# A change to a kernel

A Trainium2 kernel in raw Bass. Each change is traced through the code before it is run; then its result is given, and at the end why.

## The inputs

The reference program's inputs, by name, type and shape:

~~~text
L0_attn_x: float32 [4, 1024, 256]
L0_attn_wq: float32 [256, 256]
L0_attn_bq: float32 [256]
L0_attn_wk: float32 [256, 256]
L0_attn_bk: float32 [256]
L0_attn_wv: float32 [256, 256]
L0_attn_bv: float32 [256]
L0_attn_wo: float32 [256, 256]
L0_attn_bo: float32 [256]
L0_ffn_sg_w: float32 [512, 256]
L0_ffn_su_w: float32 [512, 256]
L0_ffn_sd_w: float32 [256, 512]
L0_ffn_router_w: float32 [8, 256]
L0_ffn_routing_bias: float32 [8]
L0_ffn_wg: float32 [8, 512, 256]
L0_ffn_wu: float32 [8, 512, 256]
L0_ffn_wd: float32 [8, 256, 512]
L1_attn_Wq: float32 [256, 256]
L1_attn_bq: float32 [256]
L1_attn_Wk: float32 [256, 64]
L1_attn_bk: float32 [64]
L1_attn_Wv: float32 [256, 64]
L1_attn_bv: float32 [64]
L1_attn_Wo: float32 [256, 256]
L1_attn_bo: float32 [256]
L1_ffn_gate_w: float32 [8, 256]
L1_ffn_W1: float32 [8, 384, 256]
L1_ffn_W2: float32 [8, 256, 192]
L1_ffn_Ws1: float32 [768, 256]
L1_ffn_Ws2: float32 [256, 384]
~~~

## The kernel

This version passes the check below. Parts that the changes do not touch are left out, as marked.

~~~python
import concourse.bass as bass
from concourse import mybir
from contextlib import ExitStack, contextmanager
F32 = mybir.dt.float32
F32R = mybir.dt.float32r
BF16 = mybir.dt.bfloat16
I32 = mybir.dt.int32
ALU = mybir.AluOpType
ACT = mybir.ActivationFunctionType
AX = mybir.AxisListType
P = 128
B, N, D = 4, 1024, 256
T = B * N // P
TB = N // P
KD = D // P
# ... lines 16 to 18 left out
NKV, GROUPS = 4, 4
def ge(eng, sem, value):
    if not (isinstance(value, int) and value <= 0):
        eng.wait_ge(sem, value)
def tiles(eng, n, unroll, step):
    for u in range(unroll):
        step(u, u)
    if n > unroll:
        with eng.Fori(1, n // unroll) as k:
            for u in range(unroll):
                step(k * unroll + u, u)
class Core:
    def __init__(self, nc, ctx):
# ... lines 32 to 34 left out
        self.mean_var = ctx.enter_context(nc.sbuf_tensor("mean_var", [P, T, 2], F32))
        self.rstd = ctx.enter_context(nc.sbuf_tensor("rstd", [P, T], F32))
        self.minus_half = ctx.enter_context(nc.sbuf_tensor("minus_half", [P, T], F32))
        self.ident = ctx.enter_context(nc.sbuf_tensor("ident", [P, P], F32))
        Phase.psum = ctx.enter_context(nc.psum_tensor("psum", [P, 8 * 512], F32))
class Phase:
    def __init__(self, nc, name):
        self.nc, self.name, self.ctx, self.next_bank = nc, name, ExitStack(), 0
# ... lines 43 to 46 left out
    def sb(self, name, shape, dt=F32):
        return self.ctx.enter_context(self.nc.sbuf_tensor(f"{self.name}_{name}", shape, dt))
    def ps(self, banks=1):
        first, self.next_bank = self.next_bank, self.next_bank + banks
        return self.psum[:, first * 512:(first + banks) * 512]
    def sem(self, name):
        sem = self.nc.alloc_semaphore(f"{self.name}_{name}")
        self.taken_semaphores.append(sem)
        return sem
# ... lines 56 to 62 left out
    def block(self):
        return self.nc.Block()
def constants(core):
    nc = core.nc
    with Phase(nc, "const") as ph:
        zeroed = ph.sem("zeroed")
        with ph.block() as block:
            @block.gpsimd
            def _(pool):
                nc.gpsimd.memset(core.minus_half[:, :], -0.5)
                nc.gpsimd.memset(core.ident[:, :], 0.0).then_inc(zeroed, 1)
                pool.wait_ge(zeroed, 1)
                nc.gpsimd.affine_select(out=core.ident[:, :], in_=core.ident[:, :], compare_op=ALU.not_equal,
                                        fill=1.0, base=0, pattern=[[-1, P]], channel_multiplier=1).then_inc(zeroed, 1)
                pool.wait_ge(zeroed, 2)
def split_weights(core, name, parts):
    nc = core.nc
    with Phase(nc, name) as ph:
# ... lines 81 to 86 left out
        with ph.block() as block:
            @block.sync
            def _(sp):
                for i, (src, _, _) in enumerate(parts):
                    ge(sp, low_done, i - 1)
                    sp.dma_start(staged(i), src).then_inc(loaded[i % 2], 16)
            @block.scalar
            def _(act):
                for i, (_, high, _) in enumerate(parts):
                    act.wait_ge(loaded[i % 2], 16 * (i // 2 + 1))
                    nc.scalar.activation(high, staged(i), ACT.Copy).then_inc(high_done, 1)
            @block.vector
            def _(dve):
                for i, (_, high, low) in enumerate(parts):
                    dve.wait_ge(high_done, i + 1)
                    nc.vector.tensor_tensor(low, staged(i), high.bitcast(F32), ALU.subtract).then_inc(low_done, 1)
class Stats:
    def __init__(self, ph, name):
# ... lines 105 to 111 left out
    def aggregate(self, dve, at, n, times, mean, factor):
# ... lines 113 to 119 left out
        nc.vector.tensor_scalar(mean, mean, factor, None, ALU.mult).then_inc(self.mean_done, 1)
        nc.vector.scalar_tensor_tensor(out=spread, in0=spread, scalar=0.25, in1=spread, op0=ALU.mult,
                                       op1=ALU.mult).then_inc(self.summed, 1)
# ... lines 123 to 125 left out
    def rstd(self, pool, out, at, n, times, minus_half, eps_added, done):
# ... lines 127 to 129 left out
        nc.gpsimd.tensor_scalar(var, var, EPS, 1.0, ALU.add, ALU.mult).then_inc(eps_added, 1)
# ... lines 131 to 140 left out
            def _(sp):
                for b in range(B):
                    sp.dma_start(core.x[:, b * TB:(b + 1) * TB, :], x_dram[b, :, :, :]).then_inc(x_in[b], 16)
            @block.vector
            def _(dve):
                for b in range(B):
                    dve.wait_ge(x_in[b], 16)
                    for i in range(b * TB, (b + 1) * TB):
                        nc.vector.bn_stats(stats.halves[:, i, :], core.x[:, i, :]).then_inc(x_stats, 1)
                dve.wait_ge(x_stats, T)
                stats.aggregate(dve, 0, T, 0, core.mean_var[:, :, 0], 0.5)
            @block.gpsimd
            def _(pool):
                stats.rstd(pool, core.rstd[:, :], 0, T, 0, core.minus_half[:, :], eps_added, rstd_done)
def residual(core, name, gather=None, project=None, out_dram=None, follow=None):
    nc = core.nc
    G = 4
    NG = T // G
    LAG = 3
    with Phase(nc, name) as ph:
# ... lines 161 to 165 left out
        if gather is not None:
            r, y_rows = gather
            rows = y_rows.rearrange("j p d -> (j p) d")
            got = ph.sb("got", [P, 2, G, 2, D])
            came = [[ph.sem(f"came{j}{t}") for t in range(G)] for j in range(2)]
# ... lines 171 to 184 stand in the diff
        if out_dram is not None:
            stored = ph.sem("stored")
        follower = follow(ph) if follow is not None else None
        STEPS = NG + 2 if follower is None else NG + LAG + 1
        WHOLE = 2
        before_of = {}
        def steps(eng, step):
            if follower is not None:
# ... lines 193 to 203 left out
        with ph.block() as block:
            @block.sync
            def _(sp):
                if project is not None:
                    sp.dma_start(bias[:, :], bias_row).then_inc(bias_in, 16)
# ... lines 209 to 217 left out
            def _(pool):
# ... lines 219 to 222 left out
                for g in range(NG + 2 if follower is None else NG + 3):
                    if gather is not None and g < NG:
                        ge(pool, added, (g - 1) * G)
                        for t in range(G):
                            for c in range(2):
                                pool.indirect_dma_start(
                                    got[:, g % 2, t, c, :], None, rows,
                                    bass.IndirectOffsetOnAxis(ap=r.slots[:, g * G + t, c:c + 1], axis=0))\
                                    .then_inc(came[g % 2][t], 16)
                    if follower is not None and g >= 3:
                        x_stats_of.rstd(pool, core.rstd[:, (g - 3) * G:(g - 2) * G], (g - 3) * G, G, g - 3,
                                        core.minus_half[:, 0:G], x_eps, rstd_x_done)
                    if 2 <= g < NG + 2:
                        y_stats_of.rstd(pool, rstd_y[:, (g - 2) * G:(g - 1) * G], (g - 2) * G, G, g - 2,
                                        core.minus_half[:, 0:G], y_eps, rstd_y_done)
                if out_dram is None and follower is None:
# ... lines 239 to 260 stand in the diff
                    for k in range(KD):
                        for at, wt in ((at_high, wo_high), (at_low, wo_high), (at_high, wo_low)):
# ... lines 263 to 273 stand in the diff
                    act.wait_ge(bias_in, 16)
                    nc.scalar.activation(bias_parts[0][:, :], bias[:, :], ACT.Copy).then_inc(bias_high, 1)
                    act.wait_ge(ones_set, 1)
                    nc.scalar.activation(ones_r[:, :], ones[:, :], ACT.Copy).then_inc(ones_kept, 1)
                def keep(i, j):
                    act.wait_ge(projected, i + 1)
                    nc.scalar.activation(core.y[:, i, :], out_ps[j][:, 0:D], ACT.Copy).then_inc(kept, 1)
                def step(g, j):
                    peeled = isinstance(g, int)
                    following = follower is not None and not (peeled and not LAG <= g < NG + LAG)
                    for t in range(G):
# ... lines 285 to 299 stand in the diff
                            nc.scalar.activation(core.y[:, i, :], core.y[:, i, :], ACT.Identity,
                                                 bias=neg_mean[:, bass.ds(i, 1)]).then_inc(centred, 1)
                        if following:
                            follower.scalar_tile(act, g - LAG, (j - LAG) % 2, t)
                    if following:
                        follower.scalar_rest(act, g - LAG)
                steps(act, step)
            @block.vector
            def _(dve):
                if project is not None:
                    dve.wait_ge(bias_high, 1)
                    nc.vector.tensor_tensor(bias_parts[1][:, :], bias[:, :], bias_parts[0][:, :].bitcast(F32),
                                            ALU.subtract).then_inc(bias_low, 1)
                def add_gathered(g, j, before):
                    for c, done in ((0, first_added), (1, added)):
                        for t in range(G):
                            i = g * G + t
                            if c == 0:
                                dve.wait_ge(came[j][t], before * 32 + 32)
                            else:
                                dve.wait_ge(first_added, i + 1)
                            nc.vector.scalar_tensor_tensor(out=core.y[:, i, :], in0=got[:, j, t, c, :],
                                                           scalar=r.weights[:, i, c:c + 1], in1=core.y[:, i, :],
# ... lines 323 to 329 stand in the diff
                    if gather is not None:
                        dve.wait_ge(added, i + 1)
                    if project is not None:
                        dve.wait_ge(kept, i + 1)
                    nc.vector.bn_stats(y_stats_of.halves[:, i, :], core.y[:, i, :]).then_inc(y_stats, 1)
                def add(i):
                    dve.wait_ge(centred, i + 1)
                    nc.vector.scalar_tensor_tensor(out=core.x[:, i, :], in0=core.y[:, i, :],
                                                   scalar=rstd_y[:, bass.ds(i, 1)], in1=core.x[:, i, :],
                                                   op0=ALU.mult, op1=ALU.add).then_inc(x_ready, 1)
                def x_halves(i):
                    if out_dram is None:
                        dve.wait_ge(x_ready, i + 1)
                        nc.vector.bn_stats(x_stats_of.halves[:, i, :], core.x[:, i, :]).then_inc(x_stats, 1)
                def step(g, j):
                    peeled = isinstance(g, int)
                    before = before_of["k"] if not peeled else g // 2
                    following = follower is not None and not (peeled and not LAG <= g < NG + LAG)
                    forming, counting, adding = (not (peeled and g >= NG), not (peeled and not 1 <= g <= NG),
# ... lines 349 to 362 stand in the diff
                            if t == 0:
                                dve.wait_ge(rstd_y_done, g - 1)
                            add((g - 2) * G + t)
                            if t >= 1:
# ... lines 367 to 372 stand in the diff
                    if adding:
                        x_halves((g - 2) * G + G - 1)
                        if follower is not None:
                            dve.wait_ge(x_stats, (g - 1) * G)
# ... lines 377 to 382 stand in the diff
def linear_attention(core, qkv_high, qkv_low, bias_q_col, bias_kv_row, zero_dram):
    nc = core.nc
    G = 4
    GROUPS_B = TB // G
    with Phase(nc, "la") as ph:
        xhat = [ph.sb(f"xhat{j}", [P, D]) for j in range(2)]
        xt_high = [ph.sb(f"xt_high{h}", [P, KD, G * P], F32R) for h in range(GROUPS_B)]
        xt_low = [ph.sb(f"xt_low{h}", [P, KD, G * P], F32R) for h in range(GROUPS_B)]
# ... lines 391 to 404 left out
        turn_ps = [ph.ps() for j in range(2)]
# ... lines 406 to 411 left out
        s = {n: ph.sem(n) for n in ("bias_in", "ones_set", "zeroed", "zeros_out", "masks", "xhat_done", "turned",
# ... lines 413 to 419 left out
        def slots(eng, slot):
            def turn(b):
                for w in range(TB):
                    slot(b, w)
# ... lines 424 to 428 left out
        with ph.block() as block:
# ... lines 430 to 457 left out
            def _(dve):
# ... lines 459 to 461 left out
                def norm(i, j):
                    ge(dve, s["turned"], i - 1)
                    nc.vector.tensor_scalar(xhat[j][:, :], core.x[:, i, :], core.mean_var[:, i, 0:1],
                                            core.rstd[:, bass.ds(i, 1)], ALU.subtract, ALU.mult)\
                        .then_inc(s["xhat_done"], 1)
# ... lines 467 to 473 left out
                def add_bias(i, j):
                    dve.wait_ge(s["projected"], i + 1)
# ... lines 476 to 579 left out
            def _(pe):
                def turn(i, j):
                    pe.wait_ge(s["xhat_done"], i + 1)
# ... lines 583 to 586 left out
                    last.then_inc(s["turned"], 1)
                def project_kv(i, w):
# ... lines 589 to 597 left out
                    last.then_inc(s["projected"], 1)
# ... lines 599 to 643 left out
class AttentionProjections:
    G = 4
    NG = T // G
    def __init__(self, core, ph, w_high, w_low, bias_col, q_dram, k_dram, v_all):
        self.core, self.nc = core, core.nc
        self.w_high, self.w_low, self.bias_col = w_high, w_low, bias_col
        self.q_dram, self.k_dram, self.v_all = q_dram, k_dram, v_all
        G = self.G
        self.xhat = [ph.sb(f"xhat{j}", [P, D]) for j in range(2)]
        self.xt_high = [ph.sb(f"xt_high{j}", [P, KD, G * P], F32R) for j in range(2)]
        self.xt_low = [ph.sb(f"xt_low{j}", [P, KD, G * P], F32R) for j in range(2)]
        self.lin = [ph.sb(f"lin{m}", [P, G * P]) for m in range(3)]
        self.high = [ph.sb(f"high{m}", [P, G * P], F32R) for m in range(3)]
        self.low = [ph.sb(f"low{m}", [P, G * P], F32R) for m in range(3)]
        self.bias = ph.sb("bias", [P, 3])
        self.turn_ps = [ph.ps() for j in range(2)]
        self.proj_ps = [ph.ps() for m in range(3)]
        self.v_ps = ph.ps()
        self.s = {n: ph.sem(n) for n in ("bias_in", "v_cleared", "xhat_done", "turned", "xt_high", "xt_low",
                                         "projected", "linear", "part_high", "part_low", "stored", "v_turned",
                                         "v_kept")}
    def turned_tile(self, u):
# ... lines 666 to 671 stand in the diff
            sp.wait_ge(s["part_low"], g * 3 + 3)
            cols = bass.ds(g * (G * P), G * P)
            for part, source in ((0, self.high), (1, self.low)):
                for m in range(2):
# ... lines 676 to 678 left out
        tiles(sp, self.NG, 2, lambda g, u: store(g))
        sp.wait_ge(s["stored"], 96 * self.NG)
    def gpsimd_begin(self, pool):
        s, v_all = self.s, self.v_all
        self.nc.gpsimd.memset(v_all[:, :, :, :], 0.0).then_inc(s["v_cleared"], 1)
        pool.wait_ge(s["v_cleared"], 1)
        self.nc.gpsimd.memset(v_all[:, :, :, DH:DH + 1], 1.0).then_inc(s["v_cleared"], 1)
    def vector_norm(self, dve, i, j):
        core, s = self.core, self.s
        ge(dve, s["turned"], i - 1)
        self.nc.vector.tensor_scalar(self.xhat[j][:, :], core.x[:, i, :], core.mean_var[:, i, 0:1],
                                     core.rstd[:, bass.ds(i, 1)], ALU.subtract, ALU.mult).then_inc(s["xhat_done"], 1)
    def vector_tile(self, dve, g, j, u):
# ... lines 692 to 697 left out
        dve.wait_ge(s["xt_high"], i + 1)
        part = slice(u * P, (u + 1) * P)
        self.nc.vector.tensor_tensor(self.xt_low[j][:, :, part], self.turned_tile(u),
                                     self.xt_high[j][:, :, part].bitcast(F32), ALU.subtract).then_inc(s["xt_low"], 1)
    def vector_rest(self, dve, g):
        s, G, nc = self.s, self.G, self.nc
# ... lines 704 to 706 left out
        for m in range(3):
            dve.wait_ge(s["part_high"], g * 3 + (m + 1))
            nc.vector.tensor_tensor(self.low[m][:, :], self.lin[m][:, :], self.high[m][:, :].bitcast(F32),
                                    ALU.subtract).then_inc(s["part_low"], 1)
# ... lines 711 to 714 left out
    def scalar_tile(self, act, g, j, u):
        s, i = self.s, g * self.G + u
        if u == 0:
            ge(act, s["projected"], g * 3 - 3)
        act.wait_ge(s["turned"], i + 1)
        self.nc.scalar.activation(self.xt_high[j][:, :, u * P:(u + 1) * P], self.turned_tile(u), ACT.Copy)\
            .then_inc(s["xt_high"], 1)
    def scalar_rest(self, act, g):
# ... lines 723 to 728 left out
        for m in range(3):
            act.wait_ge(s["projected"], g * 3 + (m + 1))
# ... lines 731 to 733 left out
            nc.scalar.activation(self.high[m][:, :], self.lin[m][:, :], ACT.Copy).then_inc(s["part_high"], 1)
    def tensor_all(self, pe):
        core, nc, s, G = self.core, self.nc, self.s, self.G
        def group(g, j):
            for u in range(G):
                i = g * G + u
                pe.wait_ge(s["xhat_done"], i + 1)
# ... lines 741 to 744 left out
                last.then_inc(s["turned"], 1)
            pe.wait_ge(s["xt_low"], g * G + G)
            for m in range(3):
# ... lines 748 to 755 left out
                last.then_inc(s["projected"], 1)
# ... lines 757 to 763 left out
def softmax_attention(core, q_dram, k_dram, v_all, negmax_dram, o_dram):
# ... lines 765 to 769 left out
    STEPS = NKV * KT
    MAXES = HEADS * QT
    KV_MAXES = GROUPS * QT
    AHEAD = 4
    HALF = HEADS // 2
    with Phase(nc, "sa") as ph:
# ... lines 776 to 798 left out
        def maxima_beside(step):
            at = (step + AHEAD) % (STEPS // 2)
# ... lines 801 to 806 left out
        with ph.block() as block:
# ... lines 808 to 1008 left out
            def _(dve):
# ... lines 1010 to 1013 left out
                def maxima_parts(b, h, half):
                    before = b * 4 + (h * 2 + half)
# ... lines 1016 to 1059 left out
def attention_normalised(core, o_dram):
    nc = core.nc
    U = 2 * B
    with Phase(nc, "an") as ph:
        o_in = [ph.sb(f"o_in{j}", [P, 512]) for j in range(NKV)]
        recip = [ph.sb(f"recip{j}", [P, 4, GROUPS]) for j in range(NKV)]
        turn_ps = [ph.ps() for j in range(NKV)]
        loaded = [ph.sem(f"loaded{j}") for j in range(NKV)]
        s = {n: ph.sem(n) for n in ("turned", "recip_done", "done")}
        with ph.block() as block:
            @block.sync
            def _(sp):
                def unit(u, _):
                    for kv in range(NKV):
                        ge(sp, s["turned"], u * NKV + (kv - NKV + 1))
                        sp.dma_start(o_in[kv][:, :], o_dram[u, kv, :, :]).then_inc(loaded[kv], 16)
                tiles(sp, U, 1, unit)
# ... lines 1077 to 1088 left out
            def _(dve):
                def unit(u, _):
                    for kv in range(NKV):
                        dve.wait_ge(s["turned"], u * NKV + (kv + 1))
                        ps = turn_ps[kv][:, :].rearrange("p (q g c) -> p q g c", q=4, g=GROUPS)
# ... lines 1094 to 1102 left out
F16 = mybir.dt.float16
E = 8
SLOT_TILES = 2 * T + E
W_SCALE = 64.0
# ... lines 1107 to 1119 left out
            def _(sp):
                for i, (src, _, _) in enumerate(parts):
                    ge(sp, low_done, i - 1)
                    sp.dma_start(staged(i), src).then_inc(loaded[i % 2], 16)
            @block.scalar
            def _(act):
                for i, (_, high, _) in enumerate(parts):
                    act.wait_ge(loaded[i % 2], 16 * (i // 2 + 1))
                    nc.scalar.activation(high, staged(i), ACT.Copy, scale=W_SCALE).then_inc(high_done, 1)
            @block.vector
            def _(dve):
                for i, (_, high, low) in enumerate(parts):
                    dve.wait_ge(high_done, i + 1)
                    nc.vector.scalar_tensor_tensor(out=low, in0=staged(i), scalar=W_SCALE, in1=high,
                                                   op0=ALU.mult, op1=ALU.subtract).then_inc(low_done, 1)
class Weights:
    def __init__(self, ph, n, F):
        self.n, self.F, self.KF = n, F, -(-F // P)
        self.up = [ph.sb(f"up_{x}", [P, n, KD, 2 * F], F16) for x in ("high", "low")]
        self.down = [ph.sb(f"down_{x}", [P, n, self.KF, D], F16) for x in ("high", "low")]
# ... lines 1140 to 1154 left out
    def part(self, half, e, u):
        if u < 2:
            return self.up[half][:, bass.ds(e, 1), u, :].rearrange("p e f -> p (e f)")
        at = slice(0, self.KF // 2) if u == 2 else slice(self.KF // 2, self.KF)
        return self.down[half][0:self.part_shape(u)[0], bass.ds(e, 1), at, :].rearrange("p e k d -> p (e k d)")
    def parts(self, up_dram, down_dram):
        F = self.F
# ... lines 1162 to 1173 left out
def shared_expert(core, name, w, x_rows, slots_of, w_next, next_dram):
    nc = core.nc
    F, KF = w.F, w.KF
# ... lines 1177 to 1181 left out
    with Phase(nc, name) as ph:
        x_in = [ph.sb(f"x_in{j}", [P, D]) for j in range(2)]
        xt = [[ph.sb(f"xt_{x}{j}", [P, KD, P], F16) for x in ("high", "low")] for j in range(2)]
        gate = [ph.sb(f"gate{j}", [P, KF * P]) for j in range(2)]
        hidden = [ph.sb(f"hidden{j}", [P, KF * P]) for j in range(2)]
        ht = [[ph.sb(f"ht_{x}{j}", [P, KF * P], F16) for x in ("high", "low")] for j in range(2)]
# ... lines 1188 to 1202 left out
        def slots(eng, slot):
            def turn(k):
                for u in range(UNROLL):
                    slot(k, u)
# ... lines 1207 to 1214 left out
        with ph.block() as block:
            @block.sync
            def _(sp):
                for e in range(E):
                    for u in range(UNROLL):
                        ge(sp, next_low, e * UNROLL + u - 1)
                        source = w_next.part_source(*next_dram, e, u)
                        sp.dma_start(staged_part(u).rearrange("p (k f) -> p k f", k=source.shape[1]), source)\
                            .then_inc(staged[u % 2], 16)
# ... lines 1224 to 1235 left out
                def high(i, j):
                    act.wait_ge(s["x_turned"], i + 1)
                    ge(act, s["lined"], i - 1)
                    nc.scalar.activation(xt[j][0][:, :, :], xt_ps[j][:, 0:D].rearrange("p (k t) -> p k t", k=KD),
                                         ACT.Copy).then_inc(s["xt_high"], 1)
# ... lines 1241 to 1266 left out
            def _(dve):
                def norm(i, j, before):
                    ge(dve, s["x_turned"], i - 1)
                    ge(dve, sent[j], before * 32)
                    nc.vector.tensor_scalar(x_in[j][:, :], core.x[:, i, :], core.mean_var[:, i, 0:1],
                                            core.rstd[:, bass.ds(i, 1)], ALU.subtract, ALU.mult)\
                        .then_inc(s["x_ready"], 1)
                def low(i, j):
                    dve.wait_ge(s["xt_high"], i + 1)
                    ge(dve, s["lined"], i - 1)
                    nc.vector.tensor_tensor(xt[j][1][:, :, :], xt_ps[j][:, 0:D].rearrange("p (k t) -> p k t", k=KD),
                                            xt[j][0][:, :, :], ALU.subtract).then_inc(s["xt_low"], 1)
                def multiply(i, j):
# ... lines 1280 to 1322 left out
            def _(pe):
                def turn(i, j):
# ... lines 1325 to 1337 left out
                def up(out, j, column):
                    for f in range(KF):
                        at = column + f * P
# ... lines 1341 to 1363 left out
def routed_experts(core, name, w, x_rows, y_rows, expert_of):
    nc = core.nc
    F, KF = w.F, w.KF
    n = SLOT_TILES
    with Phase(nc, name) as ph:
        x_in = [ph.sb(f"x_in{j}", [P, D]) for j in range(2)]
        xt = [[ph.sb(f"xt_{x}{j}", [P, KD, P], F16) for x in ("high", "low")] for j in range(2)]
        gate = [ph.sb(f"gate{j}", [P, F]) for j in range(2)]
        hidden = [ph.sb(f"hidden{j}", [P, F]) for j in range(2)]
        ht = [[ph.sb(f"ht_{x}{j}", [P, KF, P], F16) for x in ("high", "low")] for j in range(2)]
# ... lines 1374 to 1394 left out
        with ph.block() as block:
            @block.sync
            def _(sp):
                def load(i, j):
                    ge(sp, s["x_turned"], i - 1)
                    sp.dma_start(x_in[j][:, :], x_rows[i, :, :]).then_inc(x_loaded[j], 16)
                tiles(sp, n, 2, load)
# ... lines 1402 to 1410 left out
            def _(act):
                def high(i, j):
                    act.wait_ge(s["x_turned"], i + 1)
                    ge(act, s["lined"], i - 1)
                    nc.scalar.activation(xt[j][0][:, :, :], blocks(xt_ps[:, 0:D]), ACT.Copy).then_inc(s["xt_high"], 1)
# ... lines 1416 to 1427 left out
                def pair(k):
# ... lines 1429 to 1439 left out
            def _(dve):
                def low(i, j):
                    dve.wait_ge(s["xt_high"], i + 1)
                    ge(dve, s["lined"], i - 1)
                    nc.vector.tensor_tensor(xt[j][1][:, :, :], blocks(xt_ps[:, 0:D]), xt[j][0][:, :, :],
                                            ALU.subtract).then_inc(s["xt_low"], 1)
                def multiply(i, j):
# ... lines 1447 to 1464 left out
                def pair(k):
                    for j in range(2):
                        i = k * 2 + j
                        peeled = isinstance(i, int)
# ... lines 1469 to 1481 left out
            def _(pe):
                def turn(i, j, before):
# ... lines 1484 to 1522 left out
                def pair(k):
                    e = experts(k)
                    for j in range(2):
                        i = k * 2 + j
                        peeled = isinstance(i, int)
# ... lines 1528 to 1540 left out
class Routing:
    def __init__(self, ph):
        self.logits = ph.sb("logits", [P, T, E])
        self.slots = ph.sb("slots", [P, T, 2], I32)
        self.weights = ph.sb("weights", [P, T, 2])
        self.expert_of = ph.sb("expert_of", [P, SLOT_TILES // 2, 4], I32)
def route(core, name, r, normalise, bias_row):
    nc = core.nc
    with Phase(nc, name) as ph:
# ... lines 1550 to 1557 left out
        before = ph.sb("before", [P, P])
# ... lines 1559 to 1577 left out
        with ph.block() as block:
            @block.sync
            def _(sp):
                if bias_row is not None:
                    sp.dma_start(bias[:, :], bias_row.to_broadcast([P, E])).then_inc(bias_in, 16)
            @block.gpsimd
            def _(pool):
                nc.gpsimd.memset(ones[:, :], 1.0).then_inc(masks, 1)
                nc.gpsimd.memset(before[:, :], 1.0).then_inc(masks, 1)
# ... lines 1587 to 1594 left out
            def _(pe):
                pe.wait_ge(masks, 5)
                pe.wait_ge(both_done, 1)
                flat = both[:, :, :].rearrange("p t e -> p (t e)")
                nc.tensor.matmul(rank_ps[:, 0:T * E], before[:, :], flat, start=True, stop=True)
                nc.tensor.matmul(total_ps[:, 0:T * E], ones[:, :], flat, start=True, stop=True).then_inc(counted, 1)
            @block.scalar
            def _(act):
                act.wait_ge(exp_ready, 1)
                nc.scalar.activation(expd[:, :, :], shifted[:, :, :], ACT.Exp).then_inc(exp_done, 1)
            @block.vector
            def _(dve):
# ... lines 1607 to 1630 left out
                if normalise:
                    nc.vector.tensor_scalar(shifted[:, :, :], top[:, :, :], -1.0, None, ALU.mult).then_inc(exp_ready, 1)
# ... lines 1633 to 1639 left out
                else:
                    nc.vector.tensor_tensor(shifted[:, :, :], top[:, :, :], top[:, :, 0:1].to_broadcast([P, T, E]),
                                            ALU.subtract).then_inc(exp_ready, 1)
# ... lines 1643 to 1662 left out
                then(nc.vector.tensor_scalar(starts[:, :], starts[:, :], float(P), None, ALU.mult))
                then(nc.vector.tensor_tensor(slot[:, :, :], slot[:, :, :],
                                             starts[:, :].unsqueeze(1).to_broadcast([P, T, E]), ALU.add))
                for c in range(2):
                    then(nc.vector.tensor_tensor(picked[:, :, :], chosen[c][:, :, :], slot[:, :, :], ALU.mult))
# ... lines 1668 to 1670 left out
                                             tile_iota[:, :].unsqueeze(2).to_broadcast([P, SLOT_TILES, E]), ALU.is_le))
                then(nc.vector.tensor_reduce(expert_f[:, :], passed[:, :, :], AX.X, ALU.add))
                pairs = expert_f[:, :].rearrange("p (k c) -> p k c", c=2)
                nc.vector.tensor_scalar(r.expert_of[:, :, 1:3], pairs, float(E - 1), None, ALU.min)
# ... lines 1675 to 1766 stand in the diff
            w = Weights(pw, E, F)
            with Phase(nc, name + "s") as ps:
                w_shared = Weights(ps, 1, shared_F)
                with Phase(nc, name + "l") as pl:
                    router = [pl.sb(f"router_{x}", [P, KD, E], F16) for x in ("high", "low")]
# ... lines 1772 to 1784 stand in the diff
        core = Core(nc, ctx)
        constants(core)
        x_dram = a["L0_attn_x"].rearrange("b (u p) d -> b p u d", p=P)
        out_dram = out.rearrange("b (u p) d -> b p u d", p=P)
        x_rows = nc.dram_tensor("x_rows", (SLOT_TILES, P, D), F32, kind="Internal").ap()
        y_rows = nc.dram_tensor("y_rows", (SLOT_TILES, P, D), F32, kind="Internal").ap()
        x_statistics(core, x_dram)
# ... lines 1792 to 1812 stand in the diff
                low = pw.sb("low", [P, KD, 3 * P], F32R)
                split_weights(core, "w2s", [(a["qkv1"][k * P:(k + 1) * P, :], high[:, k, :], low[:, k, :])
                                            for k in range(KD)])
                residual(core, "m0g", gather=(r, y_rows), follow=lambda phase: AttentionProjections(
                    core, phase, high, low, a["bias_qkv1"], q_dram, k_dram, v_all))
# ... lines 1818 to 1834 stand in the diff
    from concourse.bass_utils import run_bass_kernel_spmd as _run
    given = {k: _np.asarray(v) for k, v in inputs.items()}
    laid = {
# ... lines 1838 to 1841 left out
        "L0_attn_wo": given["L0_attn_wo"],
        "bias_o0": given["L0_attn_bo"][None, :],
# ... lines 1844 to 1853 left out
        "down0": given["L0_ffn_wd"].transpose(0, 2, 1),
# ... lines 1855 to 1858 left out
        "down1": given["L1_ffn_W2"].transpose(0, 2, 1),
    }
    nc = _bacc.Bacc("TRN2", target_bir_lowering=False, num_devices=1)
    arrays, args = {}, {}
    for name, v in laid.items():
        v = _np.ascontiguousarray(v)
# ... lines 1865 to 1869 stand in the diff
~~~

## The check

Each version is built for the chip and then run in the instruction-level simulator with its race detector on. The run must end, and the outputs must be finite and agree with the reference within bounds. A version can fail by a data race, a semaphore race, a deadlock, NaN or inf, wrong values, a read of memory that it has not written, or a refusal by the build. The simulator fills memory that was never written with NaN and refuses most reads of bytes that still belong to an earlier tile.

## Change 1, to the kernel above

~~~diff
--- before.py
+++ after.py
@@ -171,14 +171,15 @@
             first_added, added = ph.sem("first_added"), ph.sem("added")
         if project is not None:
             wo_high, wo_low, bias_row = project
-            at_high = [ph.sb(f"at_high{j}", [P, KD, P], F32R) for j in range(G)]
-            at_low = [ph.sb(f"at_low{j}", [P, KD, P], F32R) for j in range(G)]
+            TURNED, OUT = (G, G) if follow is None else (3, 2)
+            at_high = [ph.sb(f"at_high{j}", [P, KD, P], F32R) for j in range(TURNED)]
+            at_low = [ph.sb(f"at_low{j}", [P, KD, P], F32R) for j in range(TURNED)]
             bias = ph.sb("bias", [1, D])
             bias_parts = [ph.sb(f"bias_{x}", [1, D], F32R) for x in ("high", "low")]
             ones = ph.sb("ones", [1, P])
             ones_r = ph.sb("ones_r", [1, P], F32R)
-            turn_ps = [ph.ps() for j in range(G)]
-            out_ps = [ph.ps() for j in range(G)]
+            turn_ps = [ph.ps() for j in range(TURNED)]
+            out_ps = [ph.ps() for j in range(OUT)]
             bias_in, ones_set, bias_high, bias_low, ones_kept = (
                 ph.sem(n) for n in ("bias_in", "ones_set", "bias_high", "bias_low", "ones_kept"))
             turned, high, low, projected, kept = (ph.sem(n) for n in ("turned", "high", "low", "projected", "kept"))
@@ -239,22 +240,22 @@
                     x_stats_of.rstd(pool, core.rstd[:, :], 0, T, 0, core.minus_half[:, :], x_eps, rstd_x_done)
             @block.tensor
             def _(pe):
-                if follower is not None:
-                    follower.tensor_all(pe)
                 if project is None:
+                    if follower is not None:
+                        follower.tensor_all(pe)
                     return
                 pe.wait_ge(bias_low, 1)
                 pe.wait_ge(ones_kept, 1)
                 def turn(i, j):
-                    ge(pe, low, i - G + 1)
+                    ge(pe, low, i - TURNED + 1)
                     for k in range(KD):
                         last = nc.tensor.transpose(turn_ps[j][:, k * P:(k + 1) * P],
                                                    core.y[:, i, k * P:(k + 1) * P], core.ident[:, :])
                     last.then_inc(turned, 1)
                 def project_tile(i, j):
                     pe.wait_ge(low, i + 1)
-                    ge(pe, kept, i - G + 1)
-                    out = out_ps[j][:, 0:D]
+                    ge(pe, kept, i - OUT + 1)
+                    out = out_ps[i % OUT][:, 0:D]
                     for part in range(2):
                         nc.tensor.matmul(out, ones_r[:, :], bias_parts[part][:, :], start=(part == 0), stop=False)
                     n = 0
@@ -263,11 +264,15 @@
                             n += 1
                             last = nc.tensor.matmul(out, at[j][:, k, :], wt[:, k, :], start=False, stop=(n == 3 * KD))
                     last.then_inc(projected, 1)
-                for i in range(T + 2):
+                for i in range(T + 2 if follower is None else T + LAG * G):
                     if i < T:
-                        turn(i, i % G)
-                    if i >= 2:
-                        project_tile(i - 2, (i - 2) % G)
+                        turn(i, i % TURNED)
+                    if 2 <= i < T + 2:
+                        project_tile(i - 2, (i - 2) % TURNED)
+                    if follower is not None and i >= LAG * G:
+                        follower.tensor_tile(pe, i - LAG * G)
+                if follower is not None:
+                    follower.tensor_end(pe)
             @block.scalar
             def _(act):
                 if project is not None:
@@ -285,15 +290,16 @@
                         if project is not None and not (peeled and g >= NG):
                             i = g * G + t
                             act.wait_ge(turned, i + 1)
-                            ge(act, projected, i - G + 1)
-                            nc.scalar.activation(at_high[t][:, :, :],
-                                                 turn_ps[t][:, 0:D].rearrange("p (k t) -> p k t", k=KD),
+                            at = i % TURNED if isinstance(i, int) else t
+                            ge(act, projected, i - TURNED + 1)
+                            nc.scalar.activation(at_high[at][:, :, :],
+                                                 turn_ps[at][:, 0:D].rearrange("p (k t) -> p k t", k=KD),
                                                  ACT.Copy).then_inc(high, 1)
                             if not (peeled and i < 2):
-                                keep(i - 2, (t - 2) % G)
+                                keep(i - 2, (t - 2) % OUT)
                             if peeled and i == T - 1:
-                                keep(i - 1, t - 1)
-                                keep(i, t)
+                                keep(i - 1, (t - 1) % OUT)
+                                keep(i, t % OUT)
                         if not (peeled and not 2 <= g < NG + 2):
                             act.wait_ge(y_stats_of.mean_done, g - 1)
                             i = (g - 2) * G + t
@@ -323,7 +329,7 @@
                                                            op0=ALU.mult, op1=ALU.add).then_inc(done, 1)
                 def lower(i, j):
                     dve.wait_ge(high, i + 1)
-                    ge(dve, projected, i - G + 1)
+                    ge(dve, projected, i - TURNED + 1)
                     nc.vector.tensor_tensor(at_low[j][:, :, :], turn_ps[j][:, 0:D].rearrange("p (k t) -> p k t", k=KD),
                                             at_high[j][:, :, :].bitcast(F32), ALU.subtract).then_inc(low, 1)
                 def y_halves(i):
@@ -349,14 +355,12 @@
                                                  not (peeled and not 2 <= g < NG + 2))
                     if forming and gather is not None:
                         add_gathered(g, j, before)
-                    if follower is not None and not (peeled and g < LAG + 1):
-                        follower.vector_rest(dve, g - LAG - 1)
                     if following:
                         dve.wait_ge(rstd_x_done, g - LAG + 1)
                         dve.wait_ge(x_stats_of.mean_done, g - LAG + 1)
                     for t in range(G):
                         if forming and project is not None:
-                            lower(g * G + t, t)
+                            lower(g * G + t, (g * G + t) % TURNED if peeled else t)
                         if counting:
                             y_halves((g - 1) * G + t)
                         if adding:
@@ -367,6 +371,8 @@
                                 x_halves((g - 2) * G + t - 1)
                         if following:
                             follower.vector_tile(dve, g - LAG, (j - LAG) % 2, t)
+                        if t == 2 and follower is not None and not (peeled and g < LAG + 1):
+                            follower.vector_rest(dve, g - LAG - 1)
                     if counting:
                         dve.wait_ge(y_stats, g * G)
                         y_stats_of.aggregate(dve, (g - 1) * G, G, g - 1, neg_mean[:, bass.ds((g - 1) * G, G)], -0.5)
@@ -377,6 +383,8 @@
                             x_stats_of.aggregate(dve, (g - 2) * G, G, g - 2,
                                                  core.mean_var[:, bass.ds((g - 2) * G, G), 0], 0.5)
                 steps(dve, step)
+                if follower is not None:
+                    follower.vector_end(dve)
                 if out_dram is None and follower is None:
                     dve.wait_ge(x_stats, T)
                     x_stats_of.aggregate(dve, 0, T, 0, core.mean_var[:, :, 0], 0.5)
@@ -666,6 +674,8 @@
         return self.turn_ps[u % 2][:, 0:D].rearrange("p (k t) -> p k t", k=KD)
     def sync_begin(self, sp):
         sp.dma_start(self.bias[:, :], self.bias_col).then_inc(self.s["bias_in"], 16)
+    def vector_end(self, dve):
+        pass
     def sync_all(self, sp):
         s, G, q_dram, k_dram = self.s, self.G, self.q_dram, self.k_dram
         def store(g):
@@ -1675,92 +1685,75 @@
                 nc.vector.tensor_scalar(r.expert_of[:, 1:, 0], pairs[:, 0:SLOT_TILES // 2 - 1, 1], float(E - 1), None,
                                         ALU.min)
                 then(nc.vector.tensor_scalar(r.expert_of[:, 0:1, 0], pairs[:, 0:1, 1], float(E - 1), None, ALU.min))
-def router_logits(core, name, router, logits):
-    nc = core.nc
-    G = 2
-    NG = T // G
-    with Phase(nc, name) as ph:
-        xhat = [ph.sb(f"xhat{j}", [P, G, D]) for j in range(2)]
-        xt = [[ph.sb(f"xt_{x}{j}", [P, G * KD, P], F16) for x in ("high", "low")] for j in range(2)]
-        turn_ps = [ph.ps() for j in range(2)]
-        logit_ps = ph.ps()
-        s = {n: ph.sem(n) for n in ("xhat_done", "turned", "high", "low", "logged", "kept")}
-        with ph.block() as block:
-            @block.tensor
-            def _(pe):
-                def turn(g, j):
-                    pe.wait_ge(s["xhat_done"], g * G + G)
-                    ge(pe, s["low"], g - 1)
-                    for u in range(G):
-                        for k in range(KD):
-                            at = u * KD + k
-                            last = nc.tensor.transpose(turn_ps[j][:, at * P:(at + 1) * P],
-                                                       xhat[j][:, u, k * P:(k + 1) * P], core.ident[:, :])
-                    last.then_inc(s["turned"], 1)
-                def multiply(g, j):
-                    pe.wait_ge(s["low"], g + 1)
-                    for u in range(G):
-                        n = 0
-                        for k in range(KD):
-                            for a in range(2):
-                                for b in range(2):
-                                    n += 1
-                                    last = nc.tensor.matmul(logit_ps[:, bass.ds(g * (G * E) + u * E, E)],
-                                                            xt[j][a][:, u * KD + k, :], router[b][:, k, :],
-                                                            start=(n == 1), stop=(n == 4 * KD))
-                    last.then_inc(s["logged"], 1)
-                def pair(k, more=True):
-                    turn(k * 2 + 1, 1)
-                    multiply(k * 2, 0)
-                    if more:
-                        turn(k * 2 + 2, 0)
-                    multiply(k * 2 + 1, 1)
-                turn(0, 0)
-                pair(0)
-                with pe.Fori(1, NG // 2 - 1) as k:
-                    pair(k)
-                pair(NG // 2 - 1, more=False)
-            @block.scalar
-            def _(act):
-                def high(g, j):
-                    act.wait_ge(s["turned"], g + 1)
-                    ge(act, s["logged"], g - 1)
-                    nc.scalar.activation(xt[j][0][:, :, :], turn_ps[j][:, :].rearrange("p (k t) -> p k t", t=P),
-                                         ACT.Copy).then_inc(s["high"], 1)
-                tiles(act, NG, 2, high)
-            @block.vector
-            def _(dve):
-                def norm(g, j):
-                    ge(dve, s["turned"], g - 1)
-                    for u in range(G):
-                        nc.vector.tensor_scalar(xhat[j][:, u, :], core.x[:, g * G + u, :],
-                                                core.mean_var[:, g * G + u, 0:1],
-                                                core.rstd[:, bass.ds(g * G + u, 1)], ALU.subtract, ALU.mult)\
-                            .then_inc(s["xhat_done"], 1)
-                def low(g, j):
-                    dve.wait_ge(s["high"], g + 1)
-                    ge(dve, s["logged"], g - 1)
-                    nc.vector.tensor_tensor(xt[j][1][:, :, :], turn_ps[j][:, :].rearrange("p (k t) -> p k t", t=P),
-                                            xt[j][0][:, :, :], ALU.subtract).then_inc(s["low"], 1)
-                norm(0, 0)
-                norm(1, 1)
-                low(0, 0)
-                norm(2, 0)
-                low(1, 1)
-                with dve.Fori(1, NG // 2 - 1) as k:
-                    norm(k * 2 + 1, 1)
-                    low(k * 2, 0)
-                    norm(k * 2 + 2, 0)
-                    low(k * 2 + 1, 1)
-                norm(NG - 1, 1)
-                low(NG - 2, 0)
-                low(NG - 1, 1)
-                dve.wait_ge(s["logged"], NG)
-                nc.vector.tensor_scalar(logits[:, :, :], logit_ps[:, 0:T * E].rearrange("p (t e) -> p t e", e=E),
-                                        1.0 / W_SCALE, None, ALU.mult).then_inc(s["kept"], 1)
-                dve.wait_ge(s["kept"], 1)
+class RouterLogits:
+    def __init__(self, core, ph, router, logits):
+        self.core, self.nc, self.router, self.logits = core, core.nc, router, logits
+        self.xhat = [ph.sb(f"xhat{j}", [P, D]) for j in range(2)]
+        self.xt = [[ph.sb(f"xt_{x}{j}", [P, KD, P], F16) for x in ("high", "low")] for j in range(2)]
+        self.turn_ps = [ph.ps() for j in range(2)]
+        self.logit_ps = ph.ps()
+        self.s = {n: ph.sem(f"router_{n}") for n in ("xhat_done", "turned", "xt_high", "xt_low", "logged", "kept")}
+    def turned_tile(self, j):
+        return self.turn_ps[j][:, 0:D].rearrange("p (k t) -> p k t", k=KD)
+    def sync_begin(self, sp):
+        pass
+    def sync_all(self, sp):
+        pass
+    def gpsimd_begin(self, pool):
+        pass
+    def vector_norm(self, dve, i, j):
+        core, s = self.core, self.s
+        ge(dve, s["turned"], i - 1)
+        self.nc.vector.tensor_scalar(self.xhat[j][:, :], core.x[:, i, :], core.mean_var[:, i, 0:1],
+                                     core.rstd[:, bass.ds(i, 1)], ALU.subtract, ALU.mult).then_inc(s["xhat_done"], 1)
+    def vector_tile(self, dve, g, j, u):
+        s, i, j = self.s, g * 4 + u, u % 2
+        if u == 0:
+            self.vector_norm(dve, i, 0)
+        if u + 1 < 4:
+            self.vector_norm(dve, i + 1, 1 - j)
+        dve.wait_ge(s["xt_high"], i + 1)
+        ge(dve, s["logged"], i - 1)
+        self.nc.vector.tensor_tensor(self.xt[j][1][:, :, :], self.turned_tile(j), self.xt[j][0][:, :, :],
+                                     ALU.subtract).then_inc(s["xt_low"], 1)
+    def vector_rest(self, dve, g):
+        pass
+    def vector_end(self, dve):
+        dve.wait_ge(self.s["logged"], T)
+        self.nc.vector.tensor_scalar(self.logits[:, :, :], self.logit_ps[:, 0:T * E].rearrange("p (t e) -> p t e", e=E),
+                                     1.0 / W_SCALE, None, ALU.mult).then_inc(self.s["kept"], 1)
+        dve.wait_ge(self.s["kept"], 1)
+    def scalar_tile(self, act, g, j, u):
+        s, i, j = self.s, g * 4 + u, u % 2
+        act.wait_ge(s["turned"], i + 1)
+        ge(act, s["logged"], i - 1)
+        self.nc.scalar.activation(self.xt[j][0][:, :, :], self.turned_tile(j), ACT.Copy).then_inc(s["xt_high"], 1)
+    def scalar_rest(self, act, g):
+        pass
+    def tensor_tile(self, pe, i):
+        s, j = self.s, i % 2
+        pe.wait_ge(s["xhat_done"], i + 1)
+        ge(pe, s["xt_low"], i - 1)
+        for k in range(KD):
+            last = self.nc.tensor.transpose(self.turn_ps[j][:, k * P:(k + 1) * P], self.xhat[j][:, k * P:(k + 1) * P],
+                                            self.core.ident[:, :])
+        last.then_inc(s["turned"], 1)
+        if i >= 1:
+            self.tensor_logits(pe, i - 1)
+    def tensor_logits(self, pe, i):
+        s, j, n = self.s, i % 2, 0
+        pe.wait_ge(s["xt_low"], i + 1)
+        for k in range(KD):
+            for a in range(2):
+                for b in range(2):
+                    n += 1
+                    last = self.nc.tensor.matmul(self.logit_ps[:, i * E:(i + 1) * E], self.xt[j][a][:, k, :],
+                                                 self.router[b][:, k, :], start=(n == 1), stop=(n == 4 * KD))
+        last.then_inc(s["logged"], 1)
+    def tensor_end(self, pe):
+        self.tensor_logits(pe, T - 1)
 @contextmanager
-def mixture(core, nc, name, F, shared_F, normalise, router_dram, bias_row, up_s, down_s, up_r, down_r, x_rows, y_rows):
+def mixture(core, nc, name, F, shared_F, normalise, router_dram, bias_row, up_s, down_s, up_r, down_r, x_rows, y_rows, before):
     with Phase(nc, name) as ph:
         r = Routing(ph)
         with Phase(nc, name + "w") as pw:
@@ -1772,13 +1765,13 @@
                     split_scaled(core, name + "ws", w_shared.parts(up_s, down_s) +
                                  [(router_dram.rearrange("(k p) e -> p k e", p=P), router[0][:, :, :],
                                    router[1][:, :, :])])
-                    router_logits(core, name + "rl", router, r.logits)
+                    before(lambda phase: RouterLogits(core, phase, router, r.logits))
                     route(core, name + "r", r, normalise, bias_row)
                 shared_expert(core, name + "fs", w_shared, x_rows, r.slots, w, (up_r, down_r))
             routed_experts(core, name + "fx", w, x_rows, y_rows, r.expert_of)
         Phase.clear_semaphores(nc)
         yield r
-def build(nc, a, out):
+def build(nc, a, out, upto=99):
     ctx = ExitStack()
     with ctx:
         Phase.taken_semaphores = []
@@ -1792,21 +1785,26 @@
         with Phase(nc, "w0") as ph:
             qkv_high = ph.sb("qkv_high", [P, KD, 3 * D], F32R)
             qkv_low = ph.sb("qkv_low", [P, KD, 3 * D], F32R)
-            wo_high = ph.sb("wo_high", [P, KD, D], F32R)
-            wo_low = ph.sb("wo_low", [P, KD, D], F32R)
             parts = []
             for k in range(KD):
                 parts.append((a["qkv0"][k * P:(k + 1) * P, :], qkv_high[:, k, :], qkv_low[:, k, :]))
-                parts.append((a["L0_attn_wo"][k * P:(k + 1) * P, :], wo_high[:, k, :], wo_low[:, k, :]))
             split_weights(core, "w0s", parts)
             linear_attention(core, qkv_high, qkv_low, a["bias_q0"], a["bias_kv0"], x_rows)
-            residual(core, "wo0", project=(wo_high, wo_low, a["bias_o0"]))
+        def projection(name, wo_dram, bias_row):
+            def before(follow):
+                with Phase(nc, name) as pw:
+                    high = pw.sb("high", [P, KD, D], F32R)
+                    low = pw.sb("low", [P, KD, D], F32R)
+                    split_weights(core, name + "s", [(wo_dram[k * P:(k + 1) * P, :], high[:, k, :], low[:, k, :])
+                                                     for k in range(KD)])
+                    residual(core, name + "r", project=(high, low, bias_row), follow=follow)
+            return before
         q_dram = nc.dram_tensor("q_scratch", (2, D, B * N), F32, kind="Internal").ap()
         k_dram = nc.dram_tensor("k_scratch", (2, NKV * DH, B * N), F32, kind="Internal").ap()
         o_dram = nc.dram_tensor("o_scratch", (2 * B, NKV, P, N // 2), F32, kind="Internal").ap()
         negmax_dram = nc.dram_tensor("negmax_scratch", (2 * B, 2, HEADS, N // 2), F32, kind="Internal").ap()
         with mixture(core, nc, "m0", 512, 512, True, a["router0"], a["bias_r0"], a["up0s"], a["down0s"], a["up0"],
-                     a["down0"], x_rows, y_rows) as r, Phase(nc, "v") as ph:
+                     a["down0"], x_rows, y_rows, projection("wo0", a["L0_attn_wo"], a["bias_o0"])) as r, Phase(nc, "v") as ph:
             v_all = ph.sb("v_all", [P, T, NKV, 32])
             with Phase(nc, "w2") as pw:
                 high = pw.sb("high", [P, KD, 3 * P], F32R)
@@ -1818,17 +1816,11 @@
             softmax_attention(core, q_dram, k_dram, v_all, negmax_dram,
                               o_dram.rearrange("(b h) k p t -> b h k p t", h=2))
         attention_normalised(core, o_dram)
-        with Phase(nc, "w3") as pw:
-            high = pw.sb("high", [P, KD, D], F32R)
-            low = pw.sb("low", [P, KD, D], F32R)
-            split_weights(core, "w3s", [(a["wo1"][k * P:(k + 1) * P, :], high[:, k, :], low[:, k, :])
-                                        for k in range(KD)])
-            residual(core, "wo1", project=(high, low, a["bias_o1"]))
         Phase.clear_semaphores(nc)
         with mixture(core, nc, "m1", 192, 384, False, a["router1"], None, a["up1s"], a["down1s"], a["up1"],
-                     a["down1"], x_rows, y_rows) as r:
+                     a["down1"], x_rows, y_rows, projection("wo1", a["wo1"], a["bias_o1"])) as r:
             residual(core, "m1g", gather=(r, y_rows), out_dram=out_dram)
-def kernel(**inputs):
+def kernel(upto=4, **inputs):
     import numpy as _np
     import concourse.bacc as _bacc
     from concourse import mybir as _mybir
@@ -1865,5 +1857,5 @@
         arrays[f"in_{name}"] = v
         args[name] = nc.dram_tensor(f"in_{name}", v.shape, _mybir.dt.from_np(v.dtype), kind="ExternalInput").ap()
     out = nc.dram_tensor("out_x", (B, N, D), _mybir.dt.float32, kind="ExternalOutput").ap()
-    build(nc, args, out)
+    build(nc, args, out, upto)
     return _run(nc, [arrays], core_ids=[0]).results[0]["out_x"]
~~~

### Trace

1. Hunks in order.
 - `residual` buffers: `at_high`, `at_low`, `turn_ps` shrink to TURNED, and `out_ps` to OUT; these are 3 and 2 when `follow` is given.
 - Tensor: `tensor_all` only without `project`; waits use TURNED/OUT; the loop runs to `T + LAG * G` = 44 and interleaves `follower.tensor_tile`, then `tensor_end`.
 - Scalar: indices become `i % TURNED`, with `keep` on `% OUT`.
 - Vector: `lower` waits and indexes by TURNED; `vector_rest` moves to t == 2; `vector_end` added.
 - `AttentionProjections.vector_end` is a stub.
 - `router_logits` becomes class `RouterLogits` (2+1 banks, six `router_*` semaphores, `xhat`, `xt`).
 - `mixture` gets `before`. `build` moves both output projections into the mixtures. `upto` is added and is unused in the printed code.

2. PSUM: 3 `turn_ps` + 2 `out_ps` + 2 router `turn_ps` + 1 `logit_ps` = 8 banks, exactly what `psum` [P, 8*512] holds. T*E = 256 fp32 columns fit `logit_ps`. Closed.

3. SBUF: does the projection fit beside the mixture weights? For F = 512 the routed weights take 96 KiB and the shared ones 12 KiB. `core.x` and `core.y` take 32 KiB each, assuming the hidden allocations follow their [P,T,D] use. High/low projection weights take 4 KiB, `at_*` 6, bias and ones 4, router buffers 4, and routing about 2. That is near 192 KiB plus small stats, against about 208 KiB usable by the Trainium skill's SBUF page. Some allocations are left out, so only the visible sum closes.

4. Are the loops peeled when a follower exists? The body of `steps` is left out. With a symbolic `g`, `at` would be `t`, and t = 3 would index past `turn_ps` of length 3. The final `keep` calls also need `peeled and i == T - 1`. The printed tensor loop uses plain Python integers. The trace therefore takes g = 0..11 as integers, with STEPS = 8+3+1 = 12.

5. First trips, projection ring. PE: turn(0), turn(1), turn(2), project(0). turn(2) needs low >= 0, and project(0) needs low >= 1. ACT at i = 2 does high(2), then keep(0) on projected >= 1. PE turn(3) needs low >= 1, so slot 0 is free of its reader. high(3) needs projected >= 1, so `at_high[0]` was consumed. project(2) needs kept >= 1, so `out_ps[0]` was drained. The three-slot and two-slot rings are guarded.

6. Router ring. norm(i) waits turned >= i-1, so transpose i-2 has read that `xhat`. PE waits xt_low >= i-1, so `turn_ps` of i-2 was read by ACT and then DVE. ACT and DVE wait logged >= i-1 before rewriting `xt`. DVE waits xt_high before reading the same bank as ACT, which meets the bank × quadrant collision rule on the Trainium skill's PSUM page. Each logit group finishes all 8 matmuls before the next `start`. A later `start` clears bits and leaves the completed columns' data alone. Closed.

7. Statistics. DVE aggregates x group g-2 in step g, and pool computes `rstd` of group g-3 in iteration g. DVE waits `rstd_x_done` >= g-2 before router group g-3. At g = 3 this is group 0, aggregated in step 2. Pool runs to g = 10, group 7. `vector_tile` norms only within a group (`u + 1 < 4`). No early read of `mean_var`.

8. Middle trip, i = 16 (g = 4, t = 0).
 - PE: turn(16), project(14) with low >= 15 and kept >= 13, tensor_tile(4) with xhat_done >= 5, logits(3) with xt_low >= 4.
 - ACT: high(16), keep(14), centre 8, scalar_tile 4.
 - DVE: lower(16), y_halves(12), add(8), norm(4), norm(5), low(4).
 norm(5) waits turned >= 4, which is transpose 3 from PE iteration 15. keep(14) needs only project(14), in the same PE iteration and ahead of tensor_tile(4). No cycle here.

9. Last forming trip, i = 31 (g = 7, t = 3): do the extra keeps fit the interleaving? ACT emits high(31), keep(29), and then because `peeled and i == T - 1`:
 `keep(i - 1, (t - 1) % OUT)` waits projected >= 31;
 `keep(i, t % OUT)` waits projected >= 32.
 Only after them, in the same t, comes `follower.scalar_tile(act, g - LAG, ...)`, which is router tile 4*4+3 = 19 and the 20th increment of `router_xt_high`.

10. What raises projected to 32? project_tile(31) is issued in PE iteration 33. Before it, iteration 32 issues project(30) and `tensor_tile(pe, 20)`. That first waits `xhat_done` >= 21; its logits(19) then waits xt_low >= 20. PE executes its stream in order, so both waits precede project(31).

11. What raises xhat_done to 21? norm(20) does. It is called by `vector_tile` with g = 5, u = 0, in DVE step g = 8, t = 0. The previous tile, u = 3 of group 4, skips `i + 1` because `u + 1 < 4` is false. Could some other call norm tile 20 early? `vector_norm` has no other printed caller for `RouterLogits`, and `vector_rest` is `pass`.

12. DVE before step 8 must finish step 7, t = 3: `vector_tile` for tile 19 has `dve.wait_ge(s["xt_high"], i + 1)`, meaning >= 20. That increment is step 9's scalar_tile(19), behind keep(31) on ACT. The cycle:
 - ACT keep(31) waits for project(31);
 - PE is held ahead of it at tensor_tile(20) for norm(20);
 - DVE is held ahead of norm(20) at add(23) for centred = 24, in front of low(19);
 - that increment stands behind keep(31) on ACT.
 Counts at the stop: projected = 31, xhat_done = 20, xt_high = 19, xt_low = 19.

13. Could earlier slack break it? Queue depth does not help, since each held wait needs an instruction issued later on another held engine. `xt_low` = 20 would also be needed by logits(19), so even an early norm(20) would leave PE blocked before project(31). The cycle is closed twice. Before the change, PE issued project(30) and project(31) with no router work between.

14. Remaining places. `core.y` is read by the moved projection after `split_scaled`, whose printed destinations are weights and router; its staging is left out. `m0g` keeps TURNED unused, and its moved `vector_rest` still precedes the later steps' tiles. The stub and `upto` are harmless. Both projections use the same code, and the first, in `m0`, already meets the cycle.

15. Weighing: rings, banks and statistics hold on the printed lines, and space appears to fit. The wait cycle at tile 31 depends on no timing. The forecast is that the first projection with a router follower stops for ever, with ACT at projected >= 32, PE at xhat_done >= 21 and DVE at centred >= 24.

Verdict before the run: it deadlocks (chance of passing: 4 in 100).

### Result

The version deadlocked.

~~~text
DeadlockException: Deadlock detected!
simulate(): machine quiescent with 19 timeline(s) still parked — deadlock:
  core 0 I-2092: parked on SemWait { wait: SyncWait { sync_type: semaphore, id: 152, ant_name: Some("wo0r_x_var_done"), wait_mode: sem_ge_imm, wait_value: Some(6), wait_reg: None }, receive_overhead_ns: 35 }
  core 0 I-2766: parked on SemWait { wait: SyncWait { sync_type: semaphore, id: 171, ant_name: Some("wo0r_router_xhat_done"), wait_mode: sem_ge_imm, wait_value: Some(21), wait_reg: None }, receive_overhead_ns: 12 }
  core 0 I-3203: parked on SemWait { wait: SyncWait { sync_type: semaphore, id: 169, ant_name: Some("wo0r_projected"), wait_mode: sem_ge_imm, wait_value: Some(32), wait_reg: None }, receive_overhead_ns: 8 }
[cut]
~~~

## Trying a fix

Step 12 found this cycle. In the message, PE is parked on `wo0r_router_xhat_done` >= 21 (tile 20) and ACT on `wo0r_projected` >= 32, the early `keep(i, t % OUT)`; Pool's `wo0r_x_var_done` >= 6 awaits DVE's unfinished step 7. The list is cut before DVE's wait.

~~~diff
--- before.py
+++ after.py
@@ -298,7 +298,6 @@
                             if not (peeled and i < 2):
                                 keep(i - 2, (t - 2) % OUT)
-                            if peeled and i == T - 1:
-                                keep(i - 1, (t - 1) % OUT)
-                                keep(i, t % OUT)
+                        if project is not None and peeled and g == NG and t < 2:
+                            keep(T - 2 + t, t % OUT)
                         if not (peeled and not 2 <= g < NG + 2):
                             act.wait_ge(y_stats_of.mean_done, g - 1)
~~~

The last two keeps now stand at g = 8, t = 0 and 1, so scalar_tile(19) follows only keep(29) and frees low(19) and norm(20). keep(30) and keep(31) need PE iterations 32 and 33, whose projections precede tiles 20 and 21. DVE reads tiles 30 and 31 only at t = 2 and 3. Counts stay the same. The risk is a later fault in lines left out, such as staging over core.y, or in the moved vector_rest. Chance of passing: 82 in 100.

The patched version passed the check.

The pass confirms that moving the keeps ends the deadlock; the patched version was not run on a chip. It cures the fault and adds no wait; `keep(30)` and `keep(31)` now stand behind router tiles 19 and 20. "follows only keep(29)" omits `high(31)` and centring tile 23. "only at t = 2 and 3" is right for step 8, and `add` reads both tiles again in step 9. That Pool's wait awaits DVE's step 7 rested on left-out lines. The moved `vector_rest` had no test alone.

## Why change 1 failed

The rule that decides the case comes from the code: each engine meets its waits in program order. Before the change neither projection passed `follow`, so nothing of a follower stood behind the early keeps on ACT.

A chip would hang too (not run): the Trainium skill's page on debugging hangs names unsatisfiable semaphore waits as a cause, and TensorE's reorder window only pulls LDWEIGHTS ahead.

The trace in hindsight. Steps 9 to 12 decided it. Step 13's second closure, logits(19) on `xt_low` >= 20, also holds in the code. Step 4 rested on the left-out body of `steps`; the parked waits and the pass of the patched version fit its peeled reading. Step 3's space total left allocations out, and the build reaching simulation settles that doubt, as it does the eight banks of step 2. The doubt of step 14 about left-out staging did not show as a failure in the patched version.

To carry over. When another engine stage is interleaved into a pipeline's tail, recheck drain code that was bunched on the last trip: each early wait must be met by an increment that does not stand behind a wait that needs, directly or through other engines, a later instruction of the waiting engine.
